# A change to a kernel

A Trainium2 kernel in raw Bass. Each change is traced through the code before it is run; then its result is given, and at the end why.

## The inputs

From the reference program:

~~~python
kernel_name = 'mk_seq_postln_d1_jaxref_r4_90f761'
_drawn_inputs = setup_inputs
def setup_inputs(seed: int=0):
    np.random.seed(seed)
    _w = jnp.asarray
    def _L0_attn_setup():
        import jax, jax.numpy as jnp
        import numpy as np
        NUM_HEADS = 16
        ATT_WINDOW = 128
        GLOBAL_SIZE = 64
        key = jax.random.key(seed)
        ks = jax.random.split(key, 10)
        B, S, HID = (1, 512, 256)
        w = lambda k: jax.random.normal(k, (HID, HID), jnp.float32) * 0.02
        b = lambda k: jax.random.normal(k, (HID,), jnp.float32) * 0.02
        return {'x': jax.random.normal(ks[0], (B, S, HID), jnp.float32), 'wq': w(ks[1]), 'bq': b(ks[2]), 'wk': w(ks[3]), 'bk': b(ks[4]), 'wv': w(ks[5]), 'bv': b(ks[6]), 'wo': w(ks[7]), 'bo': b(ks[8])}
    _L0_attn_in = _L0_attn_setup()
    def _L0_ffn_setup():
        import jax, jax.numpy as jnp
        import numpy as np
        B, T, D, E, H = (8, 512, 256, 8, 64)
        LN_EPS = 1e-05
        key = jax.random.key(seed)
        ks = jax.random.split(key, 4)
        return {'x': jax.random.normal(ks[0], (B, T, D), dtype=jnp.float32), 'Wg': jax.random.normal(ks[1], (E, D), dtype=jnp.float32) * 0.02, 'ln_scale': jnp.ones((E, D), dtype=jnp.float32), 'ln_bias': jnp.zeros((E, D), dtype=jnp.float32), 'W1': jax.random.normal(ks[2], (E, D, H), dtype=jnp.float32) * 0.02, 'b1': jnp.zeros((E, H), dtype=jnp.float32), 'W2': jax.random.normal(ks[3], (E, H, D), dtype=jnp.float32) * 0.02, 'b2': jnp.zeros((E, D), dtype=jnp.float32)}
    _L0_ffn_in = _L0_ffn_setup()
    _d = {'L0_attn_x': _L0_attn_in['x'], 'L0_attn_wq': _L0_attn_in['wq'], 'L0_attn_bq': _L0_attn_in['bq'], 'L0_attn_wk': _L0_attn_in['wk'], 'L0_attn_bk': _L0_attn_in['bk'], 'L0_attn_wv': _L0_attn_in['wv'], 'L0_attn_bv': _L0_attn_in['bv'], 'L0_attn_wo': _L0_attn_in['wo'], 'L0_attn_bo': _L0_attn_in['bo'], 'L0_ffn_Wg': _L0_ffn_in['Wg'], 'L0_ffn_ln_scale': _L0_ffn_in['ln_scale'], 'L0_ffn_ln_bias': _L0_ffn_in['ln_bias'], 'L0_ffn_W1': _L0_ffn_in['W1'], 'L0_ffn_b1': _L0_ffn_in['b1'], 'L0_ffn_W2': _L0_ffn_in['W2'], 'L0_ffn_b2': _L0_ffn_in['b2']}
    _x0 = _d['L0_attn_x']
    _d['L0_attn_x'] = jax.random.normal(jax.random.fold_in(jax.random.key(seed), 1), (2, 2048, 256), dtype=_x0.dtype)
    del _x0
    return _d
def setup_inputs(seed=0):
    import zlib
    import numpy as np
    out = dict(_drawn_inputs(seed))
    spreads = {'L0_ffn_ln_scale': (1.0, 0.6),
     'L0_ffn_ln_bias': (0.0, 2.0),
     'L0_ffn_b1': (0.0, 0.8),
     'L0_ffn_b2': (0.0, 0.1)}
    factors = {'L0_attn_wq': 8.0,
     'L0_attn_bq': 8.0,
     'L0_attn_wk': 8.0,
     'L0_attn_bk': 40.745,
     'L0_attn_wv': 8.0,
     'L0_attn_bv': 4.929,
     'L0_attn_wo': 5.678,
     'L0_attn_bo': 5.328}
    for name, (base, spread) in spreads.items():
        noise = np.random.default_rng([zlib.crc32(name.encode()), seed]).standard_normal(out[name].shape)
        drawn = base * np.exp(spread * noise) if base else spread * noise
        out[name] = jnp.asarray(drawn.astype(out[name].dtype))
    for name, factor in factors.items():
        out[name] = (out[name] * factor).astype(out[name].dtype)
    return out
~~~

## The kernel

This version passes the check below. Parts that the changes do not touch are left out, as marked.

~~~python
import concourse.bass as bass
from concourse import mybir
from contextlib import ExitStack
def windowed_attention_then_top1_experts(
    nc: bass.Bass,
    x_dram: bass.AP,
    wq_dram: bass.AP,
    bq_dram: bass.AP,
    wk_dram: bass.AP,
    bk_dram: bass.AP,
    wv_dram: bass.AP,
    bv_dram: bass.AP,
# ... lines 13 to 22 left out
):
    fp32 = mybir.dt.float32
    bf16 = mybir.dt.bfloat16
    i32 = mybir.dt.int32
# ... lines 27 to 30 left out
    P = 128
    B, S, HID = x_dram.shape
    HEADS = 16
# ... lines 34 to 38 left out
    NW = B * S // WINDOW
    WPB = S // WINDOW
    KC = HID // P
    QUADS = 4
    UNITS = 4
    HPU = HEADS // UNITS
# ... lines 45 to 50 left out
    EXPERTS, _, EH = w1_dram.shape
    FC = EXPERTS * EH // P
# ... lines 53 to 56 left out
    NVEC = 3 * EXPERTS + 3
# ... lines 58 to 62 left out
    ctx = ExitStack()
    with ctx:
        def sb(name, shape, dt=fp32):
            return ctx.enter_context(nc.sbuf_tensor(name, shape, dt))
# ... lines 67 to 91 stand in the diff
        neg_zero_w = sb("neg_zero_w", [P, P])
# ... lines 93 to 107 stand in the diff
        k_part = [sb(f"k_part{i}", [P, 2, KC, QUADS, P], fp32r) for i in range(2)]
        va = sb("va", [P, 2, HEADS * VP])
# ... lines 110 to 112 left out
        dg, pg, vg = shifted, probs, va[:, 1, :]
# ... lines 114 to 120 left out
        aT = sb("aT_t", [P, 2, KC, P])
# ... lines 122 to 125 left out
        stats = sb("stats_t", [P, NW * 2])
        rs1 = sb("rs1", [P, NW])
# ... lines 128 to 145 stand in the diff
        pick = sb("pick", [3 * EXPERTS, FC, P], bf16)
        rank = sb("rank", [P, EXPERTS])
        rank_i = sb("rank_i", [P, EXPERTS], i32)
# ... lines 149 to 154 left out
        hit = sb("hit", [P, TG, EXPERTS])
        onehot = sb("onehot", [P, TG, 3, EXPERTS], bf16)
        ohT = sb("ohT", [3 * EXPERTS, 2, GT], bf16)
        hT = xsum[:, 1, :].rearrange("p (f n) -> p f n", f=FC)
        hm = table[:, 0:4096].rearrange("p (b f n) -> p b f n", b=2, f=FC)
# ... lines 160 to 166 left out
        ps = ctx.enter_context(nc.psum_tensor("ps", [P, 8, 512], fp32))
        ps_score = [ps[:, 0, :], ps[:, 1, :]]
        ps_dT = [ps[:, 2, :], ps[:, 3, :]]
        ps_xq = ps[:, 4, :]
        ps_kv = ps[:, 5, :]
        ps_rao = ps[:, 6, :]
        ps_pv = ps[:, 7, :]
        def batch_bank(b):
            return ps_dT[0] if b == 0 else ps_pv
# ... lines 176 to 191 left out
        def need(eng, s, count):
            if not isinstance(count, int) or count > 0:
                eng.wait_ge(s, count)
        ld_xg, ld_bo, ld_gate, ld_w1, ld_w2, ld_b = (
            sem(n) for n in ("ld_xg", "ld_bo", "ld_gate", "ld_w1", "ld_w2", "ld_b"))
# ... lines 197 to 200 left out
        consts_ready = sem("consts_ready")
        table_zero = sem("table_zero")
# ... lines 203 to 208 stand in the diff
        xgT_ready = sem("xgT_ready")
        qg_in_psum = sem("qg_in_psum")
# ... lines 211 to 217 left out
        out_bias_ready = sem("out_bias_ready")
# ... lines 219 to 236 left out
        vall_ready = sem("vall_ready")
        ffn_w_ready = sem("ffn_w_ready")
# ... lines 239 to 244 stand in the diff
        q_ready = sem("q_ready")
        k_in_psum = sem("k_in_psum")
        v_in_psum = sem("v_in_psum")
# ... lines 248 to 266 left out
        num_ready = sem("num_ready")
        rden_ready = sem("rden_ready")
# ... lines 269 to 274 stand in the diff
        bn_ready = sem("bn_ready")
        stats_ready = sem("stats_ready")
# ... lines 277 to 307 left out
        WQ, WK, WV, WO = range(4)
# ... lines 309 to 312 left out
        def attention_steps(eng, step, first):
            for t in range(first, LOOP_A[0]):
                step(t, t % 2)
            with eng.Fori(LOOP_A[0], LOOP_A[1] - 1, 2) as t:
                for k in range(2):
                    step(t + k, (LOOP_A[0] + k) % 2, steady=True)
            for t in range(LOOP_A[1], NW + 2):
                step(t, t % 2)
# ... lines 321 to 323 left out
        def expert_steps(eng, step):
            for n in range(LOOP_B[0]):
                step(n, n % 2)
            with eng.Fori(LOOP_B[0], LOOP_B[1] - 1, 2) as n:
                for k in range(2):
                    step(n + k, (LOOP_B[0] + k) % 2, steady=True)
            for n in range(LOOP_B[1], NG + 2):
                step(n, n % 2)
# ... lines 332 to 334 left out
        def _(sp):
            sp.dma_start(xg[:], x_dram.rearrange("b (g s) d -> (b g) s d", s=STRIDE)[:, 0, :]).then_inc(ld_xg, 16)
            for i, w in enumerate((wq_dram, wk_dram, wv_dram, wo_dram)):
                sp.dma_start(w_raw[:, i, :, :], w.rearrange("(c p) n -> p c n", p=P)).then_inc(ld_w[i], 16)
            def step(t, p, steady=False):
                if live(t + 2, steady):
                    need(sp, xT_in_psum, t + 1)
                    sp.dma_start(xs[:, p, :], x_w[:, bass.ds(t + 2, 1), :]).then_inc(xs_ready[p], 16)
                if live(t - 3, steady):
                    sp.wait_ge(centred, t - 2)
                    sp.dma_start(row(rows, t - 3, HID), residual[:, 1 - p, :]).then_inc(kept[1 - p], 16)
            for t in (-2, -1):
                step(t, t % 2)
            rows_v = rows[:].rearrange("p (w d) -> p w d", d=HID)
            for i in range(8):
# ... lines 350 to 356 stand in the diff
                        sp.dma_start(w1[:, c, :, :], w1_dram[:, c * P:(c + 1) * P, :].rearrange("e p h -> p e h")).then_inc(ld_w1, 16)
            to_table = table[0:P:STRIDE, :].rearrange("a (w c) -> a w c", c=EXW)
            by_window = scratch.rearrange("(w a) c -> a w c", a=GPW)
            sp.wait_ge(gs_max, 2 * UNITS)
            sp.dma_start(scratch[:, NV:EXW], g_row[:, NV:EXW]).then_inc(g_stored, 16)
            sp.wait_ge(g_stored, 16)
            sp.wait_ge(table_zero, 1)
            sp.dma_start(to_table[:, :, NV:EXW], by_window[:, :, NV:EXW]).then_inc(guards_in_table, 16)
            sp.wait_ge(g_sums_ready, 1)
# ... lines 366 to 373 stand in the diff
                out_t = out_dram.rearrange("b (w p) d -> p (b w) d", p=P)
                if not steady and n == NG + 1:
                    for j in range(2):
                        half = slice(j * TG // 2, (j + 1) * TG // 2)
                        sp.wait_ge(last_out_ready, j + 1)
                        sp.dma_start(out_t[:, (n - 2) * TG:(n - 1) * TG, :][:, half, :], yout[:, p, half, :]).then_inc(stored[p], 16)
                elif live_group(n - 2, steady):
                    sp.wait_ge(yout_ready, n - 1)
                    sp.dma_start(out_t[:, bass.ds((n - 2) * TG, TG), :], yout[:, p, :, :]).then_inc(stored[p], 16)
            expert_steps(sp, step)
            sp.wait_ge(stored[0], 16 * (NG // 2))
            sp.wait_ge(stored[1], 16 * (NG // 2 + 1))
        @block.gpsimd
        def _(pool):
# ... lines 388 to 396 left out
            pool.iota(cid[:], pattern=[[1, P]], base=0, channel_multiplier=0).then_inc(pool_const, 1)
            pool.affine_select(out=pick[:].rearrange("r c (k h) -> r c k h", k=EPC), in_=pick[:].rearrange("r c (k h) -> r c k h", k=EPC),
                               compare_op=ALU.not_equal, fill=1.0, base=0,
                               pattern=[[-EPC, FC], [-1, EPC], [0, EH]], channel_multiplier=1).then_inc(pool_const, 1)
            pool.iota(rank_i[:], pattern=[[-1, EXPERTS]], base=EXPERTS, channel_multiplier=0).then_inc(pool_const, 1)
# ... lines 402 to 405 left out
            def query_low(slot):
                return pool.tensor_tensor(q_part[1][:, slot], qf[:], q_part[0][:, slot].bitcast(fp32), ALU.subtract)
            for part in k_part:
                pool.memset(part[:, 0].bitcast(fp32), 0.0).then_inc(k_zero[0], 1)
            def sum_windows(b):
# ... lines 411 to 414 left out
                pool.tensor_tensor(xsum[:, b, 0:n], rows[:, base:base + n], rows[:, base + n:base + 2 * n],
                                   ALU.add).then_inc(pool_step, 1)
                k = 1
                while n > HID:
                    n //= 2
                    pool.wait_ge(pool_step, 4 * b + k)
# ... lines 421 to 426 stand in the diff
                need(pool, h_in_psum, 4 * (n - 1))
                pool.wait_ge(high_ready, 2 * n + pair + 1)
                pool.tensor_tensor(xh_part[1][:, p, :, half], xhT[:, p, :, half], xh_part[0][:, p, :, half].bitcast(fp32),
                                   ALU.subtract).then_inc(low_ready, 1)
            def step(t, p, steady=False):
                nxt, cur, prev, pp = (live(t + k, steady) for k in (1, 0, -1, -2))
                def cut(u):
# ... lines 434 to 439 stand in the diff
                    if not steady and t == 1:
                        pool.wait_ge(sums_in_table, 16)
# ... lines 442 to 445 left out
                    pool.tensor_tensor(r, r, e[:, 0:HEADS].unsqueeze(2).broadcast_to([P, HEADS, VA]),
                                       ALU.mult).then_inc(rest_step, 1)
                    pool.tensor_tensor(wide(gl[:]), wide(table[:, bass.ds((t - 1) * EXW, NV)]),
                                       e[:, HEADS:2 * HEADS].unsqueeze(2).broadcast_to([P, HEADS, VA]),
                                       ALU.mult).then_inc(rest_step, 1)
                    pool.wait_ge(rest_step, 3 * t - 1)
                    pool.tensor_tensor(rest[:, 1 - p, :], rest[:, 1 - p, :], gl[:], ALU.add).then_inc(rest_step, 1)
# ... lines 453 to 458 stand in the diff
                    pool.tensor_tensor(biased[:, p, :], row(rows, t - 2, HID), out_bias[:], ALU.add).then_inc(biased_ready, 1)
                if nxt:
# ... lines 461 to 465 left out
                if live(t - 3, steady):
                    pool.wait_ge(stats_ready, t - 2)
                    pool.tensor_tensor(residual[:, 1 - p, :], residual[:, 1 - p, :],
                                       mean_var[:, 1 - p, 0:1].broadcast_to([P, HID]), ALU.subtract).then_inc(centred, 1)
                if cur:
# ... lines 471 to 473 left out
                    pool.tensor_tensor(e_arg[:, p, 0:HEADS], zeros16[:], guard[:, p, :], ALU.subtract)
                    pool.tensor_tensor(e_arg[:, p, HEADS:2 * HEADS], table[:, bass.ds(t * EXW + NV, HEADS)],
                                       guard[:, p, :], ALU.subtract).then_inc(e_arg_ready, 1)
                if prev:
                    need(pool, aT_in_psum, t - 2)
                    pool.wait_ge(rden_ready, t)
                    pool.tensor_tensor(attn[:, 1 - p, :].rearrange("p (h e) -> p h e", e=DH),
                                       wide(num[:, 1 - p, :])[:, :, 0:DH],
                                       rden[:, 1 - p, :].unsqueeze(2).broadcast_to([P, HEADS, DH]),
                                       ALU.mult).then_inc(attn_ready, 1)
            step(-1, 1)
            sum_windows(1)
            attention_steps(pool, step, first=0)
            pool.wait_ge(stats_ready, NW)
            last = (NW - 1) % 2
            pool.tensor_tensor(residual[:, last, :], residual[:, last, :],
                               mean_var[:, last, 0:1].broadcast_to([P, HID]), ALU.subtract).then_inc(centred, 1)
            def step(n, p, steady=False):
                pp = live_group(n - 2, steady) and (steady or n < NG + 1)
                if pp:
                    need(pool, stored[p], 16 * ((n - 2) // 2))
                    pool.wait_ge(ystat_ready, n - 1)
                    pool.tensor_tensor(yout[:, p, :, :], ysum[:, p, :, :], ystat[:, p, :, 0:1].broadcast_to([P, TG, HID]),
                                       ALU.subtract).then_inc(y_centred, 1)
# ... lines 498 to 500 left out
                if pp:
                    pool.wait_ge(y_centred, n - 1)
                    pool.wait_ge(yrs_ready, n - 1)
                    pool.tensor_tensor(yout[:, p, :, :], yout[:, p, :, :],
                                       yrs[:, p, :].unsqueeze(2).broadcast_to([P, TG, HID]), ALU.mult).then_inc(yout_ready, 1)
            expert_steps(pool, step)
        @block.scalar
        def _(act):
            for i, src in enumerate((wg_dram, ln_scale_dram, ln_bias_dram)):
                act.dma_start(vec_rows[EXPERTS * i:EXPERTS * (i + 1), :], src).then_inc(ld_gate, 16)
            for i, src in enumerate((bq_dram, bk_dram, bv_dram)):
                act.dma_start(vec_rows[3 * EXPERTS + i:3 * EXPERTS + i + 1, :],
# ... lines 513 to 516 left out
            def copy(dst, src):
                return act.activation(dst, src, ACT.Copy)
            def query_high(slot):
                return copy(q_part[0][:, slot], qf[:])
# ... lines 521 to 524 left out
            def key_high(slot):
                for q in range(QUADS):
                    last = copy(k_part[0][quad(q), slot, :, q, :], kf[quad(q), :, :])
                return last
            act.wait_ge(xgT_in_psum, 1)
            copy(xgT[:].rearrange("p c n -> p (c n)"), ps[:, 5, 0:HID]).then_inc(xgT_ready, 1)
            act.wait_ge(vecT_in_psum, 1)
            copy(b1[:], ps[:, 4, KC * NVEC:KC * NVEC + FC])
            copy(vecT[:].rearrange("p c n -> p (c n)"), ps[:, 4, 0:KC * NVEC]).then_inc(vecT_ready, 1)
# ... lines 534 to 539 stand in the diff
            act.wait_ge(kgf_ready, 1)
            act.wait_ge(k_zero[1], 1)
# ... lines 542 to 546 left out
            copy(padded(vg)[:, :, 0:DH], ps[:, 4, HID:2 * HID].rearrange("p (h e) -> p h e", e=DH)).then_inc(vg_ready, 1)
            def keep_xsumT(b):
                act.wait_ge(xsumT_in_psum, b + 1)
                copy(xsumT[:, b, :, :].rearrange("p c n -> p (c n)"), batch_bank(b)[:, 0:HID]).then_inc(xsumT_ready, 1)
# ... lines 551 to 562 left out
            def keep_logits(n):
                need(act, z_in_psum, n)
                act.wait_ge(zT_in_psum, n + 1)
                copy(zT[:], group_banks(n)[2][:, 0:P]).then_inc(zT_ready, 1)
            def keep_onehot(n, p):
                need(act, y_in_psum, 4 * (n - 1))
                act.wait_ge(ohT_in_psum, n + 1)
                act.activation(ohT[:, p, :], group_banks(n)[2][0:3 * EXPERTS, 2 * P:2 * P + GT // 2].bitcast(bf16),
                               ACT.Copy).then_inc(ohT_ready, 1)
            def step(t, p, steady=False):
                nxt, cur, prev, pp = (live(t + k, steady) for k in (1, 0, -1, -2))
                def exp(w, u):
# ... lines 575 to 577 left out
                    act.activation(probs[:, u, :], ps_dT[u % 2], ACT.Exp).then_inc(probs_ready, 1)
# ... lines 579 to 584 left out
                    act.activation(e_val[:, 1 - p, :], e_arg[:, 1 - p, :], ACT.Exp).then_inc(e_ready, 1)
                if nxt:
# ... lines 587 to 600 stand in the diff
                        act.wait_ge(k_zero[0], 2)
                    need(act, scores_in_psum, 4 * t)
                    need(act, k_ready, t + 1)
                    act.wait_ge(k_in_psum, t + 2)
                    key_rows(ps_kv).then_inc(kf_ready, 1)
# ... lines 606 to 611 left out
                if prev:
                    need(act, sums_in_psum, t - 1)
                    act.wait_ge(pv_in_psum, 4 * t)
                    copy(pvT[:], ps_pv).then_inc(pvT_ready, 1)
# ... lines 616 to 625 left out
                if nxt:
                    act.wait_ge(v_in_psum, t + 2)
                    need(act, pv_in_psum, 4 * t)
                    copy(padded(va[:, 1 - p, :])[:, :, 0:DH],
                         ps_kv[:, HID:2 * HID].rearrange("p (h e) -> p h e", e=DH)).then_inc(v_ready, 1)
# ... lines 631 to 639 left out
            copy(pvT[:], ps_pv).then_inc(g_pvT_ready, 1)
# ... lines 641 to 647 left out
            def step(n, p, steady=False):
                nxt, cur, prev = (live_group(n + k, steady) for k in (1, 0, -1))
# ... lines 650 to 668 left out
        def _(dve):
# ... lines 670 to 684 left out
            for i in (WQ, WK):
                dve.wait_ge(wT_in_psum, i + 1)
                dve.tensor_copy(wT[:, i, :, :].rearrange("p c n -> p (c n)"), ps[:, i, :]).then_inc(wqk_ready, 1)
# ... lines 688 to 709 left out
            dve.tensor_copy(bv_wide[:], bv_col.unsqueeze(2).broadcast_to([P, KC, P])).then_inc(consts_ready, 1)
# ... lines 711 to 726 left out
            dve.tensor_tensor(q_part[1][:, 1], qf[:], q_part[0][:, 1].bitcast(fp32), ALU.subtract).then_inc(qg_ready, 1)
# ... lines 728 to 742 left out
            def subtract(u):
                dve.wait_ge(gs_max, 2 * UNITS)
# ... lines 745 to 759 left out
            def factors(first, end, k0, k1):
                part = slice(first, end)
                var = stats[:].rearrange("p (w s) -> p w s", s=2)[:, part, 1]
                n, r = NEWTON_STEPS, rs1[:, part]
                for k in range(k0, k1):
# ... lines 765 to 767 left out
                    else:
                        dve.wait_ge(ln_step, (0 if first == 0 else FACTOR_STEPS - 1) + k)
# ... lines 770 to 819 left out
            queries(1, ps_xq[:, HID:2 * HID]).then_inc(qf_ready, 1)
            dve.wait_ge(gs_max, UNITS)
            dve.tensor_scalar(g_row[:, NV:EXW], mg_raw[:], 0.0, None, ALU.max).then_inc(gs_max, UNITS)
            for u in range(UNITS):
                subtract(u)
            def step(t, p, steady=False):
                nxt, cur, prev, pp = (live(t + k, steady) for k in (1, 0, -1, -2))
# ... lines 827 to 836 left out
                def shift(u):
                    need(dve, dT_in_psum, 4 * t + u - 3)
                    dve.wait_ge(guard_ready, 4 * t + u + 1)
                    dve.tensor_tensor(keys(shifted[:, u, :]), keys(ps_score[u % 2]),
                                      by_head(guard[:, p, :], u).unsqueeze(2).broadcast_to([P, HPU, P]),
                                      ALU.subtract).then_inc(shifted_ready, 1)
# ... lines 843 to 857 left out
                if not steady and t == NW + 1:
                    dve.wait_ge(b1_in_psum, 1)
                    for k in range(EPC):
                        part = slice(k * EH, (k + 1) * EH)
# ... lines 862 to 867 left out
                if cur:
# ... lines 869 to 872 left out
                    dve.tensor_tensor(rest[:, p, :], ps_rao[:, 0:NV], v_all[:, bass.ds(t // WPB * NV, NV)],
                                      ALU.add).then_inc(rest_ready, 1)
# ... lines 875 to 893 left out
                if nxt:
                    queries(1, ps_xq[:, HID:2 * HID]).then_inc(qf_ready, 1)
# ... lines 896 to 921 left out
                if pp:
                    need(dve, kept[p], 16 * ((t - 2) // 2))
                    dve.wait_ge(o_in_psum, t - 1)
                    dve.wait_ge(biased_ready, t - 1)
                    dve.tensor_tensor(residual[:, p, :], ps_rao[:, 0:HID], biased[:, p, :], ALU.add).then_inc(residual_ready, 1)
# ... lines 927 to 941 left out
                if not steady and t == NW:
# ... lines 943 to 946 left out
                    for pair in range(2):
                        half = slice(pair * 2 * P, (pair + 1) * 2 * P)
                        dve.tensor_tensor(xh_part[1][:, 0, :, half], xhT[:, 0, :, half], xh_part[0][:, 0, :, half].bitcast(fp32),
                                          ALU.subtract).then_inc(low_ready, 1)
# ... lines 951 to 956 left out
            for c in range(KC):
                last = dve.tensor_tensor(w1s[:, c, :].rearrange("p (e h) -> p e h", h=EH), w1[:, c, :, :],
                                         vecT[:, c, EXPERTS:2 * EXPERTS].unsqueeze(2).broadcast_to([P, EXPERTS, EH]), ALU.mult)
# ... lines 960 to 962 left out
            dve.tensor_tensor(low[:], w1s, high[:].bitcast(fp32), ALU.subtract)
# ... lines 964 to 966 left out
            link(dve.tensor_copy(b2_h[:, 0, :], b2_f))
            link(dve.tensor_tensor(b2_t[0], b2_f, b2_h[:, 0, :], ALU.subtract))
            link(dve.tensor_copy(b2_h[:, 1, :], b2_t[0]))
            link(dve.tensor_tensor(b2_t[1], b2_t[0], b2_h[:, 1, :], ALU.subtract))
            link(dve.tensor_tensor(b2_sel[:, 1:2], b2_sel[:, 0:1], b2_sel[:, 2:3], ALU.add))
            link(dve.tensor_scalar(b2_sel[:, 1:2], b2_sel[:, 1:2], -1.0, 1.0, ALU.mult, ALU.add))
            rs = slice(0, 3 * EXPERTS)
            link(dve.tensor_scalar(b2_t[2], b2_t[1], b2_sel[rs, 2:3], None, ALU.mult))
            link(dve.scalar_tensor_tensor(b2_t[0], b2_h[:, 1, :], b2_sel[rs, 1:2], b2_t[2], ALU.mult, ALU.add))
            dve.scalar_tensor_tensor(b2_stack[:], b2_h[:, 0, :], b2_sel[rs, 0:1], b2_t[0], ALU.mult, ALU.add)
# ... lines 977 to 983 stand in the diff
            last = (NW - 1) % 2
# ... lines 985 to 992 left out
            def step(n, p, steady=False):
                nxt, cur, prev, pp = (live_group(n + k, steady) for k in (1, 0, -1, -2))
                y = yrs[:, p, :]
                def newton(k):
                    at = NEWTON_STEPS * (n - 2)
                    if k == 0:
                        dve.wait_ge(ystat_ready, n - 1)
                        last = dve.tensor_scalar(yvar[:], ystat[:, p, :, 1], EPS, None, ALU.add)
# ... lines 1001 to 1007 left out
                def newtons(first, end):
                    if pp:
                        for k in range(first, end):
                            newton(k)
                def finish(j):
# ... lines 1013 to 1016 left out
                    dve.scalar_tensor_tensor(ysum[:, 1 - p, j, :], row(rows, w, HID), rs1[:, bass.ds(w, 1)],
                                             ps[:, 4 + j % 2, 0:HID], ALU.mult, ALU.add).then_inc(ysum_ready, 1)
# ... lines 1019 to 1058 left out
        def _(pe):
            mm = nc.tensor.matmul
            def product(out, lhsT, rhs):
                for c in range(KC):
                    last = mm(out, lhsT(c), rhs(c), start=(c == 0), stop=(c == KC - 1))
                return last
            pe.wait_ge(pool_const, 6)
            pe.wait_ge(ld_xg, 16)
            for c in range(KC):
                last = nc.tensor.transpose(ps[:, 5, c * P:(c + 1) * P], xg[:, c * P:(c + 1) * P], ident[:])
            last.then_inc(xgT_in_psum, 1)
            for i in range(4):
                pe.wait_ge(ld_w[i], 16)
                for oc in range(KC):
                    for ic in range(KC):
                        last = nc.tensor.transpose(ps[:, i, ic * HID + oc * P:ic * HID + (oc + 1) * P],
                                                   w_raw[:, i, oc, ic * P:(ic + 1) * P], ident[:])
# ... lines 1076 to 1080 left out
            last = nc.tensor.transpose(ps[:, 4, KC * NVEC:KC * NVEC + FC], b1_rows[:], ident[0:FC, 0:FC])
# ... lines 1082 to 1084 left out
            for o in range(KC):
                last = product(ps[:, 7, o * P:(o + 1) * P], lambda c: wT[:, WK, c, o * P:(o + 1) * P], lambda c: xgT[:, c, :])
            last.then_inc(kg_in_psum, 1)
            for o in range(KC):
                last = product(ps[:, 6, o * P:(o + 1) * P], lambda c: wT[:, WQ, c, o * P:(o + 1) * P], lambda c: xgT[:, c, :])
# ... lines 1090 to 1097 stand in the diff
            def sum_rows(b):
                pe.wait_ge(pool_step, 4 * (b + 1))
                for c in range(KC):
                    last = mm(batch_bank(b)[:, c * P:(c + 1) * P], xsum[:, b, c * P:(c + 1) * P], zero_w[:], start=True, stop=True)
                last.then_inc(xsumT_in_psum, 1)
            def sum_values(b):
                pe.wait_ge(xsumT_ready, b + 1)
                product(batch_bank(b)[:, HID:2 * HID], lambda c: xsumT[:, b, c, :], lambda c: wT[:, WV, c, :]).then_inc(vall_in_psum, 1)
            def window_sums(t, p):
                need(pe, residual_ready, t - 1)
                pe.wait_ge(v_ready, t + 2)
                mm(ps_rao[:, 0:NV], neg_zero_w[:], padded(va[:, 1 - p, :])[:, :, 0:VA], start=True, stop=True).then_inc(r_in_psum, 1)
# ... lines 1110 to 1119 left out
            def logits(n, p):
                pe.wait_ge(xhT_ready, 2 * n + 2)
                need(pe, ohT_ready, n)
                for k in range(KC):
                    for j in range(TG):
                        last = mm(group_banks(n)[2][quad(j), 0:P], gate[:, k, :], xhT[:, p, k, j * P:(j + 1) * P],
# ... lines 1126 to 1136 left out
            def step(t, p, steady=False):
                nxt, cur, prev, pp = (live(t + k, steady) for k in (1, 0, -1, -2))
# ... lines 1139 to 1170 left out
                if nxt:
                    need(pe, qf_ready, t + 1)
                    pe.wait_ge(xs_ready[1 - p], 16 * ((t + 1) // 2 + 1))
                    for c in range(KC):
                        last = nc.tensor.transpose(ps_xq[:, c * P:(c + 1) * P], xs[:, 1 - p, c * P:(c + 1) * P], ident[:])
# ... lines 1176 to 1183 left out
                if not steady and t == NW + 1:
                    pe.wait_ge(ld_w1, 16 * KC)
                    for f in range(FC):
                        last = product(ps[:, 0, f * EPC:(f + 1) * EPC],
                                       lambda c: w1[:, c, f * EPC:(f + 1) * EPC, :].rearrange("p e h -> p (e h)"),
                                       lambda c: vecT[:, c, 2 * EXPERTS + f * EPC:2 * EXPERTS + (f + 1) * EPC])
                    last.then_inc(b1_in_psum, 1)
                if pp:
# ... lines 1192 to 1194 left out
                    for c in range(KC):
                        last = nc.tensor.transpose(ps_rao[:, c * P:(c + 1) * P], attn[:, p, c * P:(c + 1) * P], ident[:])
                    last.then_inc(aT_in_psum, 1)
                if nxt:
                    pe.wait_ge(xT_ready, t + 2)
                    need(pe, v_ready, t + 1)
                    for o in range(KC):
                        last = product(ps_kv[:, o * P:(o + 1) * P], lambda c: wT[:, WK, c, o * P:(o + 1) * P],
                                       lambda c: xT[:, 1 - p, c, :])
                    last.then_inc(k_in_psum, 1)
                    for o in range(KC):
                        last = product(ps_xq[:, HID + o * P:HID + (o + 1) * P], lambda c: wT[:, WQ, c, o * P:(o + 1) * P],
# ... lines 1207 to 1213 stand in the diff
                        pe.wait_ge(vall_ready, 1)
                    turn(t, 0)
                if prev:
                    weigh(t - 1, 2, 1 - p)
                    weigh(t - 1, 3, 1 - p)
# ... lines 1219 to 1226 stand in the diff
                    scores(3)
                    turn(t, 1)
                if prev:
                    pe.wait_ge(pvT_ready, t)
                    for i in range(UNITS):
                        last = nc.tensor.transpose(ps_pv[:, i * P:(i + 1) * P], pvT[:, i * P:(i + 1) * P], ident[:])
# ... lines 1233 to 1235 left out
                if nxt and (steady or t >= 0):
                    window_sums(t, p)
                if not steady and t == 0:
                    pe.wait_ge(out_bias_ready, 1)
                    sum_rows(1)
            pe.wait_ge(qg_ready, 1)
            pe.wait_ge(kg_ready, 1)
# ... lines 1243 to 1248 stand in the diff
                for i in range(HPU):
                    last = nc.tensor.transpose(ps[:, u, i * P:(i + 1) * P], dg[:, u, i * P:(i + 1) * P], ident[:])
                last.then_inc(gT_in_psum, 1)
            for u in range(UNITS):
                pe.wait_ge(g_probs, u + 1)
                for i, h in enumerate(heads_of(u)):
                    last = mm(ps_pv[quad(i), u * P:(u + 1) * P], vg[:, h * VP:(h + 1) * VP], pg[:, u, i * P:(i + 1) * P],
# ... lines 1256 to 1260 left out
            for i in range(UNITS):
                last = nc.tensor.transpose(ps_pv[:, i * P:(i + 1) * P], pvT[:, i * P:(i + 1) * P], ident[:])
# ... lines 1263 to 1266 left out
            product(ps_pv[:, 0:HID], lambda c: bv_wide[:, c, :], lambda c: wT[:, WO, c, :]).then_inc(bias_in_psum, 1)
            attention_steps(pe, step, first=0)
            pe.wait_ge(ld_w2, 16)
            def step(n, p, steady=False):
                nxt, cur, prev = (live_group(n + k, steady) for k in (1, 0, -1))
                for c in range(FC):
                    if cur:
                        if c == 0:
                            if not steady and n == 0:
                                pe.wait_ge(ffn_w_ready, 1)
# ... lines 1277 to 1283 stand in the diff
                        last.then_inc(h_in_psum, 1)
                        if c == 0:
                            pe.wait_ge(ohT_ready, n + 1)
                        need(pe, hm_ready, 4 * n + c - 1)
                        mm(ps[:, 2 + c % 2, :], pick[:, c, :], ohT[:, p, :], start=True, stop=True).then_inc(mask_in_psum, 1)
                    if nxt and c < 2:
                        turn_rows(n + 1, c)
                    if nxt and c == 3:
                        turn_onehot(n + 1)
                    if nxt and c == 2:
# ... lines 1294 to 1296 left out
                    if prev:
# ... lines 1298 to 1302 left out
                        for f in range(FC):
                            mm(y, hm[:, 1 - p, f, c * P:(c + 1) * P], w2[:, f, :], start=(f == 0), stop=False)
                        mm(y, ohT[:, 1 - p, c * P:(c + 1) * P], b2_stack[:], start=False, stop=True).then_inc(y_in_psum, 1)
                        if nxt and c == 2:
                            turn_logits(n + 1)
            expert_steps(pe, step)
# ... lines 1309 to 1323 left out
    for i, (shape, dtype) in enumerate(_OUTS):
# ... lines 1325 to 1330 left out
~~~

## The check

Each version is built for the chip and then run in the instruction-level simulator with its race detector on. The run must end, and the outputs must be finite and agree with the reference within bounds. A version can fail by a data race, a semaphore race, a deadlock, NaN or inf, wrong values, a read of memory that it has not written, or a refusal by the build. The simulator fills memory that was never written with NaN and refuses most reads of bytes that still belong to an earlier tile. The race detector takes semaphore waits and drains, with what follows from them, as order. Queue order serves between TensorE's matmuls and transposes, except in the row-tile case below; on another engine it does not order a compute instruction's write after an earlier compute instruction's read, whatever the distance. It also counts as data races, when nothing orders them, two engines on one PSUM bank and 32-partition quadrant, reads included; two matmuls from different row tiles of one tiling mode into one bank and quadrant; and two Pool instructions in which different Q7 cores both read or both write the same 16 partitions, the cores being counted from each operand's start partition. A wait on an engine's compute instruction covers its earlier compute instructions. Most reads of SBUF or PSUM bytes last written under another tensor's name are refused, padding included.

## Change 1, to the kernel above

~~~diff
--- before.py
+++ after.py
@@ -67,25 +67,31 @@
         def sem(name):
             return ctx.enter_context(nc.semaphore(name))
         with ExitStack() as first:
-            w_raw = first.enter_context(nc.sbuf_tensor("w_raw", [P, 4, KC, HID], fp32))
-            shifted = first.enter_context(nc.sbuf_tensor("shifted", [P, UNITS, HPU * P], fp32))
-            probs = first.enter_context(nc.sbuf_tensor("probs", [P, UNITS, HPU * P], fp32))
+            def early_sb(name, shape, dt=fp32):
+                return first.enter_context(nc.sbuf_tensor(name, shape, dt))
+            w_raw = early_sb("w_raw", [P, 4, KC, HID])
+            shifted = early_sb("shifted", [P, UNITS, HPU * P])
+            probs = early_sb("probs", [P, UNITS, HPU * P])
+            xg = early_sb("xg", [P, HID])
+            xgT = early_sb("xgT", [P, KC, P])
+            cid = early_sb("cid", [P, P], i32)
+            cbits = early_sb("cbits", [P, P], i32)
+            cvals = early_sb("cvals", [P, P])
         w1_part = [sb(f"w1_part{i}", [P, KC, EXPERTS * EH], fp32r) for i in range(2)]
         xh_part = [sb(f"xh_part{i}", [P, 2, KC, GT], fp32r) for i in range(2)]
+        a_part = [sb(f"a_part{i}", [P, KC, P], fp32r) for i in range(2)]
+        x_part = [sb(f"x_part{i}", [P, KC, P], fp32r) for i in range(2)]
+        wv_part = [sb(f"wv_part{i}", [P, KC, HID], fp32r) for i in range(2)]
+        wo_part = [sb(f"wo_part{i}", [P, KC, HID], fp32r) for i in range(2)]
         rows = sb("rows", [P, NW * HID])
-        xg = sb("xg", [P, HID])
         wT = sb("wT", [P, 4, KC, HID])
         bv_wide = sb("bv_wide", [P, KC, P])
-        bo_wide = sb("bo_wide", [P, HID])
         out_bias = sb("out_bias", [P, HID])
         ident = sb("ident", [P, P])
         ident_b = sb("ident_b", [P, P], bf16)
         pid = sb("pid", [P, 1], i32)
-        cid = sb("cid", [P, P], i32)
         pbits = sb("pbits", [P, 4], i32)
         pvals = sb("pvals", [P, 4])
-        cbits = sb("cbits", [P, P], i32)
-        cvals = sb("cvals", [P, P])
         is_glob = sb("is_glob", [P, 1])
         q_scale = sb("q_scale", [P, 2, P])
         zero_w = sb("zero_w", [P, P])
@@ -93,15 +99,16 @@
         cut_cols = sb("cut_cols", [P, HPU, GPW])
         zeros16 = sb("zeros16", [P, HEADS])
         g_factor = sb("g_factor", [P, P])
-        xgT = sb("xgT", [P, KC, P])
         mg_raw = sb("mg_raw", [P, HEADS])
         g_row = sb("g_row", [P, EXW])
         table = sb("table", [P, NW * EXW])
         xsum = sb("xsum", [P, B, WPB // 2 * HID])
         xsumT = sb("xsumT", [P, B, KC, P])
         v_all = sb("v_all", [P, B * NV])
-        xs = sb("xs", [P, 2, HID])
-        xT = sb("xT", [P, 2, KC, P])
+        with ExitStack() as attention_only:
+            xs = attention_only.enter_context(nc.sbuf_tensor("xs", [P, 2, HID], fp32))
+            xT = attention_only.enter_context(nc.sbuf_tensor("xT", [P, 2, KC, P], fp32))
+        w2 = sb("w2", [P, FC, HID])
         qf = sb("qf", [P, KC, 2, P])
         kf = sb("kf", [P, KC, P])
         q_part = [sb(f"q_part{i}", [P, 2, KC, 2, P], fp32r) for i in range(2)]
@@ -128,18 +135,16 @@
         var1 = sb("var1", [P, NW])
         rs2 = sb("rs2", [P, NW])
         nt = sb("newton_t", [P, NW])
-        ny = sb("newton_y", [P, NW])
         nx = sb("newton_x", [P, NW])
         vec_rows = sb("vec_rows", [NVEC, HID])
         vecT = sb("vecT", [P, KC, NVEC])
         bq_col, bk_col, bv_col = (vecT[:, :, 3 * EXPERTS + i] for i in range(3))
         b1_rows = sb("b1_rows", [FC, P])
         w1 = sb("w1", [P, KC, EXPERTS, EH])
-        w2 = sb("w2", [P, FC, HID])
         b1 = sb("b1", [P, FC])
         b1s = sb("b1s", [P, FC])
         b2_f = attn[0:3 * EXPERTS, 0, :]
-        b2_h = sb("b2_h", [3 * EXPERTS, 3, HID], bf16)
+        b2_h = sb("b2_h", [3 * EXPERTS, 2, HID], bf16)
         b2_sel = sb("b2_sel", [P, 3])
         b2_t = [residual[0:3 * EXPERTS, 0, :], residual[0:3 * EXPERTS, 1, :], biased[0:3 * EXPERTS, 0, :]]
         b2_stack = sb("b2_stack", [3 * EXPERTS, HID], bf16)
@@ -203,6 +208,8 @@
         wT_in_psum = sem("wT_in_psum")
         wqk_ready = sem("wqk_ready")
         wvo_ready = sem("wvo_ready")
+        wvo_high_ready = sem("wvo_high_ready")
+        wvo_low_ready = sem("wvo_low_ready")
         vecT_in_psum = sem("vecT_in_psum")
         vecT_ready = sem("vecT_ready")
         xgT_in_psum = sem("xgT_in_psum")
@@ -239,6 +246,8 @@
         xs_ready = [sem("xs_ready0"), sem("xs_ready1")]
         xT_in_psum = sem("xT_in_psum")
         xT_ready = sem("xT_ready")
+        x_high_ready = sem("x_high_ready")
+        x_low_ready = sem("x_low_ready")
         q_in_psum = sem("q_in_psum")
         qf_ready = sem("qf_ready")
         q_high_ready = sem("q_high_ready")
@@ -269,6 +278,8 @@
         attn_ready = sem("attn_ready")
         aT_in_psum = sem("aT_in_psum")
         aT_ready = sem("aT_ready")
+        a_high_ready = sem("a_high_ready")
+        a_low_ready = sem("a_low_ready")
         o_in_psum = sem("o_in_psum")
         biased_ready = sem("biased_ready")
         residual_ready = sem("residual_ready")
@@ -350,7 +361,7 @@
                 k = NW // 8
                 sp.dma_start(rows_v[:, i * k:(i + 1) * k, :], x_w[:, i * k:(i + 1) * k, :]).then_inc(ld_x[i], 16)
                 if i == 3:
-                    sp.dma_start(bo_wide[:], bo_dram.rearrange("(a n) -> a n", a=1).broadcast_to([P, HID])).then_inc(ld_bo, 16)
+                    sp.dma_start(out_bias[:], bo_dram.rearrange("(a n) -> a n", a=1).broadcast_to([P, HID])).then_inc(ld_bo, 16)
                     for k in range(3):
                         sp.dma_start(b2_f[EXPERTS * k:EXPERTS * (k + 1), :], b2_dram).then_inc(ld_b, 16)
                     for c in range(KC):
@@ -366,8 +377,9 @@
             sp.dma_start(scratch[:, 0:NV], g_row[:, 0:NV]).then_inc(g_stored, 16)
             sp.wait_ge(g_stored, 32)
             sp.dma_start(to_table[:, :, 0:NV], by_window[:, :, 0:NV]).then_inc(sums_in_table, 16)
+            attention_steps(sp, step, first=0)
+            sp.wait_ge(v_in_psum, NW)
             sp.dma_start(w2[:], w2_dram.rearrange("(c e) h d -> (e h) c d", e=EPC)).then_inc(ld_w2, 16)
-            attention_steps(sp, step, first=0)
             sp.wait_ge(centred, NW)
             sp.dma_start(row(rows, NW - 1, HID), residual[:, (NW - 1) % 2, :]).then_inc(kept[(NW - 1) % 2], 16)
             def step(n, p, steady=False):
@@ -421,6 +433,9 @@
                     done = pool.tensor_tensor(xsum[:, b, 0:n], xsum[:, b, 0:n], xsum[:, b, n:2 * n], ALU.add)
                     done.then_inc(pool_step, 1)
                     k += 1
+            for i, part in enumerate((wv_part, wo_part)):
+                pool.wait_ge(wvo_high_ready, i + 1)
+                pool.tensor_tensor(part[1][:], wT[:, WV + i, :, :], part[0][:].bitcast(fp32), ALU.subtract).then_inc(wvo_low_ready, 1)
             sum_windows(0)
             def take_low(n, p, pair):
                 half = slice(pair * 2 * P, (pair + 1) * 2 * P)
@@ -434,6 +449,10 @@
                     pool.wait_ge(shifted_ready, 4 * t + u + 1)
                     part = shifted[:, u, :].rearrange("p (h j) -> p h j", j=P)[:, :, 0:P:STRIDE]
                     pool.tensor_tensor(part, part, cut_cols[:], ALU.add).then_inc(cut_ready, 1)
+                if nxt:
+                    pool.wait_ge(x_high_ready, t + 2)
+                    pool.tensor_tensor(x_part[1][:], xT[:, 1 - p, :, :], x_part[0][:].bitcast(fp32),
+                                       ALU.subtract).then_inc(x_low_ready, 1)
                 if cur:
                     cut(0)
                 if prev:
@@ -453,6 +472,9 @@
                 if cur:
                     cut(1)
                 if pp:
+                    pool.wait_ge(a_high_ready, t - 1)
+                    pool.tensor_tensor(a_part[1][:], aT[:, p, :, :], a_part[0][:].bitcast(fp32),
+                                       ALU.subtract).then_inc(a_low_ready, 1)
                     if not steady and t == 2:
                         pool.wait_ge(out_bias_ready, 1)
                     need(pool, residual_ready, t - 3)
@@ -534,6 +556,9 @@
             for i in (WV, WO):
                 act.wait_ge(wT_in_psum, i + 1)
                 copy(wT[:, i, :, :].rearrange("p c n -> p (c n)"), ps[:, i, :]).then_inc(wvo_ready, 1)
+            for i, part in enumerate((wv_part, wo_part)):
+                act.wait_ge(wvo_ready, i + 1)
+                copy(part[0][:], wT[:, WV + i, :, :]).then_inc(wvo_high_ready, 1)
             act.wait_ge(kg_in_psum, 1)
             act.wait_ge(vecT_ready, 1)
             key_rows(ps[:, 7, :]).then_inc(kgf_ready, 1)
@@ -587,14 +612,16 @@
                     need(act, v_in_psum, t)
                     act.wait_ge(xT_in_psum, t + 2)
                     copy(xT[:, 1 - p, :, :].rearrange("p c n -> p (c n)"), ps_xq[:, 0:HID]).then_inc(xT_ready, 1)
+                    copy(x_part[0][:].rearrange("p c n -> p (c n)"), ps_xq[:, 0:HID]).then_inc(x_high_ready, 1)
                 if prev:
                     exp(t - 1, 3)
                 if not steady and t == NW:
                     evacuate(0, 0, 1, True)
                 if pp:
-                    need(act, o_in_psum, t - 3)
+                    need(act, o_in_psum, t - 2)
                     act.wait_ge(aT_in_psum, t - 1)
                     copy(aT[:, p, :, :].rearrange("p c n -> p (c n)"), ps_rao[:, 0:HID]).then_inc(aT_ready, 1)
+                    copy(a_part[0][:].rearrange("p c n -> p (c n)"), ps_rao[:, 0:HID]).then_inc(a_high_ready, 1)
                 if nxt:
                     if not steady and t == -1:
                         act.wait_ge(kg_ready, 1)
@@ -977,7 +1004,7 @@
             keep_values(0)
             dve.wait_ge(bias_in_psum, 1)
             dve.wait_ge(ld_bo, 16)
-            dve.tensor_tensor(out_bias[:], ps_pv[:, 0:HID], bo_wide[:], ALU.add).then_inc(out_bias_ready, 1)
+            dve.tensor_tensor(out_bias[:], ps_pv[:, 0:HID], out_bias[:], ALU.add).then_inc(out_bias_ready, 1)
             dve.wait_ge(vall_ready, 1)
             dve.wait_ge(guards_in_table, 16)
             attention_steps(dve, step, first=0)
@@ -1090,8 +1117,14 @@
             last.then_inc(qg_in_psum, 1)
             pe.wait_ge(wvo_ready, 2)
             product(ps[:, 4, HID:2 * HID], lambda c: xgT[:, c, :], lambda c: wT[:, WV, c, :]).then_inc(vg_in_psum, 1)
+            SPLIT = ((0, 0), (1, 0), (0, 1))
+            def split_product(out, rows_part, w_part):
+                terms = [(a, b, c) for a, b in SPLIT for c in range(KC)]
+                for i, (a, b, c) in enumerate(terms):
+                    last = mm(out, rows_part[a][:, c, :], w_part[b][:, c, :], start=(i == 0), stop=(i == len(terms) - 1))
+                return last
             def score(bank, slot, u):
-                for i, (a, b) in enumerate(((0, 0), (1, 0), (0, 1))):
+                for i, (a, b) in enumerate(SPLIT):
                     last = mm(bank, q_part[a][:, slot, u // 2, u % 2, :], k_part[b][:, slot, u // 2, :, :].rearrange("p q j -> p (q j)"),
                               start=(i == 0), stop=(i == 2))
                 return last
@@ -1207,7 +1240,8 @@
                                        lambda c: xT[:, 1 - p, c, :])
                     last.then_inc(q_in_psum, 1)
                     pe.wait_ge(kf_ready, t + 2)
-                    product(ps_kv[:, HID:2 * HID], lambda c: xT[:, 1 - p, c, :], lambda c: wT[:, WV, c, :]).then_inc(v_in_psum, 1)
+                    pe.wait_ge(x_low_ready, t + 2)
+                    split_product(ps_kv[:, HID:2 * HID], x_part, wv_part).then_inc(v_in_psum, 1)
                 if cur:
                     scores(2)
                     if not steady and t == 0:
@@ -1219,8 +1253,8 @@
                 if not steady and t == NW:
                     logits(0, 0)
                 if pp:
-                    pe.wait_ge(aT_ready, t - 1)
-                    product(ps_rao[:, 0:HID], lambda c: aT[:, p, c, :], lambda c: wT[:, WO, c, :]).then_inc(o_in_psum, 1)
+                    pe.wait_ge(a_low_ready, t - 1)
+                    split_product(ps_rao[:, 0:HID], a_part, wo_part).then_inc(o_in_psum, 1)
                 if not steady and t == NW + 1:
                     turn_onehot(0)
                 if cur:
@@ -1243,6 +1277,7 @@
             for u in range(UNITS):
                 score(ps[:, u, :], 1, u).then_inc(gs_in_psum, 1)
             pe.wait_ge(vg_ready, 1)
+            pe.wait_ge(wvo_low_ready, 2)
             step(-1, 1)
             for u in range(UNITS):
                 pe.wait_ge(gs_shifted, u + 1)
@@ -1277,7 +1312,7 @@
                             pe.wait_ge(high_ready, 2 * n + 2)
                             pe.wait_ge(low_ready, 2 * n + 2)
                         need(pe, h_ready, 4 * n + c - 1)
-                        terms = [(k, a, b) for k in range(KC) for a, b in ((0, 0), (1, 0), (0, 1))]
+                        terms = [(k, a, b) for k in range(KC) for a, b in SPLIT]
                         for i, (k, a, b) in enumerate(terms):
                             last = mm(ps[:, c % 2, :], w1_part[a][:, k, c * P:(c + 1) * P],
                                       xh_part[b][:, p, k, :], start=(i == 0), stop=(i == len(terms) - 1))
~~~

### Trace

1. The diff, hunk by hunk.
   - `xg`, `xgT`, `cid`, `cbits` and `cvals` join `w_raw`, `shifted` and `probs` in the early stack. New fp32r pairs `a_part`, `x_part`, `wv_part` and `wo_part` appear, and `bo_wide` goes.
   - `xs` and `xT` are allocated in a stack that closes at once, and `w2` follows. `ny` goes and `b2_h` shrinks from 3 to 2 planes.
   - New semaphores: `wvo_high_ready`, `wvo_low_ready`, `x_high_ready`, `x_low_ready`, `a_high_ready`, `a_low_ready`.
   - SP: `bo` is loaded into `out_bias`; the `w2` load moves behind attention and `v_in_psum`.
   - Pool: low parts of wv/wo, x (`nxt`) and a (`pp`).
   - ACT: high parts of wv/wo, x and a; the `o_in_psum` wait goes from t-3 to t-2.
   - DVE: `out_bias` is added in place.
   - PE: `split_product` for V (bank 5) and O (bank 6), with new waits on `x_low_ready`, `a_low_ready` and `wvo_low_ready`.

2. The overlay in the early stack. `w_raw`, `shifted` and `probs` take 8192 bytes each, 24576 in all. `xg` is at 24576, `xgT` at 25600, `cid` at 26624, `cbits` at 27136, and `cvals` at 27648 up to 28160. The later `w1_part` pair takes 8192 and `xh_part` 16384, so in allocation order `a_part0` falls on `xg`, `a_part1` on `xgT`, `x_part0` on `cid` and `cbits`, and `x_part1` on `cvals` and 512 bytes more. Do the constants die in time? The first `x_part0` write, at t = -1, waits for `xT_in_psum` >= 1. PE reaches that transpose only after `pe.wait_ge(qg_ready, 1)`, which DVE raises after its constants code, so DVE's earlier reads are covered. `xg` and `xgT` are read by PE transposes and products that precede the aT transposes in PE order. Readers of the constants in unseen lines cannot be judged.

3. `w2` on `xs` and `xT`. 2048 + 2048 bytes equals the 4096 of `w2`. SP waits for `v_in_psum` >= NW. V runs for t = -1 to NW-2, which is NW increments. The last V follows the xs transposes and the K and Q products in PE order, and it follows Pool's read of `xT` through `x_low_ready`. The load is thus behind every printed reader, and PE still has `pe.wait_ge(ld_w2, 16)` before the experts.

4. `out_bias` in place: DVE waits for `ld_bo` >= 16, reads and writes the same elements, and Pool waits for `out_bias_ready`. Closed. `b2_h` is indexed only 0 and 1 in the printed lines. Closed.

5. Weight parts. ACT waits for `wvo_ready` i+1 and writes part 0; Pool waits for `wvo_high_ready` i+1 and writes part 1; PE waits for `wvo_low_ready` 2 before `step(-1, 1)`. Pool does this ahead of `sum_windows(0)`, and its printed waits there ask only for ACT's copies. All operands are SBUF, as Pool needs.

6. The x path, ACT side, at t = -1 (p = 1). ACT waits for `xT_in_psum` >= 1, then issues two copies from `ps_xq[:, 0:HID]`, that is bank 4, all 128 partitions. The first ends in `.then_inc(xT_ready, 1)`, the second, new one in `.then_inc(x_high_ready, 1)`. So `xT_ready` = 1 says that the first copy is done, and nothing about the second.

7. The x path, PE side, same step. PE runs `pe.wait_ge(xT_ready, t + 2)`, which is 1, and `need(pe, v_ready, t + 1)`, which is 0 and emits no wait. Then come the K products into `ps_kv` (bank 5) with `k_in_psum`, then the Q products into `ps_xq[:, HID + o * P:HID + (o + 1) * P]`. That is columns 256 to 511 of bank 4, all four quadrants. Between the K increment and the Q loop no line waits; the printed lines run on without a gap.

8. Question: does anything hold Q behind ACT's second read of bank 4? `pe.wait_ge(kf_ready, t + 2)` and `pe.wait_ge(x_low_ready, t + 2)` both come after the Q products and their `q_in_psum` increment. Those would cover the second copy, but only for V. Before Q the last wait on ACT is `xT_ready`, raised one instruction too early. The K matmuls only make delay, which is not an order. In the reverse direction, ACT's second copy waits for no Q product. The two accesses therefore stand unordered, with a TensorE write and a ScalarE read in one bank and the same quadrants. The Trainium skill's PSUM page says that these collide even at disjoint columns and asks for a semaphore guard by bank × quadrant. Before the change the sole ACT read of this bank half in a `nxt` step carried `xT_ready`, so the guard was complete.

9. A middle step, t = 10: PE waits for `xT_ready` 12 and `v_ready` 11. ACT's `v_ready` 11 belongs to step 9, before both copies of step 10. The pair is open again. The last, t = NW-2, is the same with `xT_ready` NW. The fault recurs in every `nxt` step.

10. Reuse of the single-buffered `x_part`. At step t ACT overwrites part 0 after `xT_in_psum` >= t+2. Those transposes come after step t-1's V in PE order, so V's reads have finished; Pool's read of part 0 came before V through `x_low_ready`. Pool's write of part 1 follows `x_high_ready` t+2. That is ordered.

11. The a path: does the same early increment hurt bank 6? ACT reads `ps_rao` twice, but PE's O product waits for `a_low_ready` t-1, which Pool raises after `a_high_ready`, that is after the second copy. `aT_ready` no longer gates a printed PE write. For `a_part` reuse, `need(act, o_in_psum, t - 2)` asks for exactly the O of the step before. No collision here.

12. Deadlock check. Pool's x subtraction opens the step and needs ACT's copies, which need PE's transposes; PE's V then needs Pool. PE's `turn(t, 0)` already stood behind `xT_ready`. Pool's a subtraction follows `cut(1)`, which needs scores that, judging by the printed order with `scores(2)` ahead of O, come earlier on PE, in lines left out. No cycle shows in the printed lines.

13. Values: high plus low with three terms of six matmuls, `start` only on the first, and K in the other half of bank 5 already drained through `kf_ready`. The sums should hold numerically.

14. Weighing: the only fault found is the bank 4 overlap of steps 7 and 8. It is present as an unordered pair on every schedule and is first met at t = -1, before any output. The forecast is a data race, in the form of a PSUM bank conflict between ACT's `x_part[0]` copy and PE's Q product.

Verdict before the run: it fails with a data race (chance of passing: 4 in 100).

### Result

The version failed with a data race.

~~~text
PsumBankConflict: PSUM bank conflict (core 0): PE WRITE(ps) and the earlier Activation READ(ps) both use PSUM bank 4, partitions 0-31, and nothing orders them: the earlier instruction is Activation instruction #25 and engine PE is only synchronized with Activation instructions through #24.
Prior Instruction I-787 : ACT Activation out=[dt.float32r@x_part0_set:[[256, 128], [1, 256]]] in=[dt.float32@ps_set+2048:[[4096, 128], [1, 256]], 0, 1, 0] func=ActivationFunctionType.Copy  update:S[x_high_ready]++1
Current Instruction I-3278 :  PE Matmult out=[dt.float32@ps_set+2304:[[4096, 128], [1, 128]]] in=[dt.float32@xT_set:[[512, 128], [1, 128]], dt.float32@wT_set:[[2048, 128], [1, 128]]] start_tensor_calc=True stop_tensor_calc=False tile_size=(128, 128) tile_position=(0, 0) 
~~~

## Trying a fix

Step 8 found it: Activation instruction #25 is the `x_part[0]` copy raising `x_high_ready`, `xT_ready` is #24, and I-3278 is the first Q matmul in bank 4. PE must wait for `x_high_ready` before Q; bank 6 is already guarded by `a_low_ready`.

~~~diff
--- before.py
+++ after.py
@@ -1230,5 +1230,5 @@
                     last.then_inc(aT_in_psum, 1)
                 if nxt:
-                    pe.wait_ge(xT_ready, t + 2)
+                    pe.wait_ge(x_high_ready, t + 2)
                     need(pe, v_ready, t + 1)
                     for o in range(KC):
~~~

`x_high_ready` reaches t + 2 with ACT's second copy, so the wait covers both bank 4 reads and the `xT` write in every `nxt` step. Both copies wait for nothing PE issues after its transposes, so no cycle arises. The remaining risk is a second fault that the first one hid: the overlays of `x_part` and `w2`, or a bank use in left-out lines. The printed orders there close, so a pass is likely. Chance of passing: 86 in 100.

The patched version passed the check.

The run confirms that ordering PE behind `x_high_ready` removes the conflict, and no hidden fault showed; the patched version was not run on a chip. The patch cures the fault but orders more than needed. It holds the K products into bank 5 behind ACT's second copy too, though they touch neither bank 4 nor `x_part`. By the printed lines, `xT_ready` kept before K and a wait for `x_high_ready` just before the Q loop would do. No printed line now waits for `xT_ready`.

## Why change 1 failed

The rule that decides this is on the Trainium skill's PSUM page: TensorE and ScalarE must not touch one bank × 32-partition quadrant at once, disjoint columns included. The check counts that pair as a race unless it is ordered. Before the change, the only printed ACT read of bank 4 in an attention step carried `xT_ready`, for which PE waited.

A chip is at risk too: where the two overlap in time, the skill page gives `PSUM_COLLISION` and mostly wrong data for the reader (not run).

The trace in hindsight. Steps 6 to 8 decided it, and the message bears them out.

The open doubts were the readers of the overlaid constants in step 2, which lie in left-out lines, and the scores order in step 12, also partly unprinted. The patched version differs from the failing one only in the semaphore of one PE wait, so the simulator found neither a race nor a deadlock there. The trace named no second fault.

To carry over. When a second read of a PSUM bank is added behind the copy whose semaphore frees that bank, check that the next TensorE write to any column of the bank and quadrant is ordered after the last read, directly or through another engine's semaphore, and not only after the first.
